# A change to a kernel

A Trainium2 kernel in raw Bass. Each change is traced through the code before it is run; then its result is given, and at the end why.

## The inputs

From the reference program:

~~~python
kernel_name = 'mk_conv_seq_d1_conv_nchw256_70c581'
~~~

The reference program's inputs, by name, type and shape:

~~~text
x: float32 [8, 256, 160, 160]
L0_conv_fusion_w: float32 [256, 1024]
L0_conv_fusion_b: float32 [256]
L0_conv_bn1_g: float32 [256]
L0_conv_bn1_b: float32 [256]
L0_conv_bn1_m: float32 [256]
L0_conv_bn1_v: float32 [256]
L0_conv_sa_w: float32 [1, 2, 7, 7]
L0_conv_ca_w1: float32 [16, 256]
L0_conv_ca_w2: float32 [256, 16]
L0_conv_proj_w: float32 [1024, 256]
L0_conv_proj_b: float32 [1024]
L0_conv_bn2_g: float32 [1024]
L0_conv_bn2_b: float32 [1024]
L0_conv_bn2_m: float32 [1024]
L0_conv_bn2_v: float32 [1024]
~~~

## The kernel

This version passes the check below.

~~~python
from contextlib import ExitStack
import concourse.bass as bass
from concourse import mybir
F32 = mybir.dt.float32
F32R = mybir.dt.float32r
BF16 = mybir.dt.bfloat16
ALU = mybir.AluOpType
ACT = mybir.ActivationFunctionType
AX = mybir.AxisListType
P = 128
EPS = 1e-5
ROWS = 5
LAG = 21
RING = 24
CHUNK = 4
STRAIGHT = 6
def haar_block(nc, x, fusion_w, fusion_b, bn1_g, bn1_b, bn1_m, bn1_v, sa_w, ca_w1, ca_w2,
               proj_w, proj_b, bn2_g, bn2_b, bn2_m, bn2_v, out):
    B, C, H, W = x.shape
    H2, W2 = H // 2, W // 2
    CT = C // P
    TILES = H2 // ROWS
    NT = B * TILES
    PX = ROWS * W2
    XP = 4 * PX
    NCH = TILES // CHUNK
    CPX = CHUNK * PX
    HID = ca_w1.shape[0]
    OC = proj_w.shape[0]
    NB = OC // P
    KS = sa_w.shape[2]
    PAD = KS // 2
    HP = H2 + 2 * PAD
    NK = 2 * KS
    assert C == 2 * P and H2 * W2 == TILES * PX and PX <= 512 and H2 <= P and W2 == H2
    assert TILES % CHUNK == 0 and RING % CHUNK == 0 and RING > LAG + 1 and LAG == TILES + 5
    x_v = x.rearrange("b (i p) h w -> b i p (h w)", p=P)
    out_v = out.rearrange("b (i p) h w -> b i p (h w)", p=P)
    sig_dram = nc.dram_tensor("sig_scratch", [1, H2 * W2], F32, kind="Internal").ap()
    with ExitStack() as ctx:
        def sb(name, shape, dt=F32):
            return ctx.enter_context(nc.sbuf_tensor(name, shape, dt))
        def sem(name):
            return ctx.enter_context(nc.semaphore(name))
        fused = sb("fused", [P, CT, RING * PX])
        xin = sb("xin", [P, 2, CT, XP])
        xre = sb("xre", [P, 2, CT, XP])
        wf = sb("wf", [P, CT, 4, C])
        wp_hi = sb("wp_hi", [P, CT, OC], F32R)
        wp_lo = sb("wp_lo", [P, CT, OC], F32R)
        y_hi = sb("y_hi", [P, 2, CT, PX], F32R)
        y_lo = sb("y_lo", [P, 2, CT, PX], F32R)
        relu = sb("relu", [P, 2, PX])
        sd = sb("sd", [P, 2, 2 * PX])
        cell = sb("cell", [P, XP])
        mx = sb("mx", [P, 2, PX])
        sm = sb("sm", [P, 2, PX])
        sigb = sb("sigb", [P, 2, CPX])
        junk = sb("junk", [P, CPX], BF16)
        maps = sb("maps", [W2, 2, HP])
        band = sb("band", [W2, NK, W2])
        sig = sb("sig", [H2, W2])
        ident = sb("ident", [P, P])
        ones = sb("ones", [P, 2])
        eye_pad = sb("eye_pad", [W2, W2 + 2 * PAD])
        taps = sb("taps", [W2, NK * KS])
        mlp_w = sb("mlp_w", [P, 4, P])
        v1 = sb("v1", [P, 5, CT])
        v2 = sb("v2", [P, 5, NB])
        t1 = sb("t1", [P, 4, CT + NB])
        bias1 = t1[:, 3, 0:CT]
        bias2 = t1[:, 3, CT:CT + NB]
        nbias2 = sb("nbias2", [P, NB])
        both = sb("both", [P, 2, CT])
        part = sb("part", [P, 2, CT, NCH])
        pool = sb("pool", [P, CT, 2])
        hid = sb("hid", [P, 2])
        logit = sb("logit", [P, CT])
        ch = sb("ch", [P, CT])
        stage = xre[:, :, :, :].rearrange("p a b c -> p (a b c)")
        fw = stage[:, 0:CT * 4 * C].rearrange("p (t q c) -> p t q c", t=CT, q=4)
        fh = stage[:, 8 * C:8 * C + CT * 4 * C].rearrange("p (t q c) -> p t q c", t=CT, q=4)
        pw = stage[:, 16 * C:16 * C + NB * C].rearrange("p (t c) -> p t c", t=NB)
        tmp = cell[:, 0:4 * C].rearrange("p (q c) -> p q c", q=4)
        tmp2 = sigb[:, :, :].rearrange("p a b -> p (a b)")[:, 0:4 * C].rearrange("p (q c) -> p q c", q=4)
        m1 = xin[:, 1, 0, 0:C]
        m2 = xin[:, 1, 1, 0:CT * P].rearrange("p (t h) -> p t h", t=CT)
        pp = [ctx.enter_context(nc.psum_tensor(f"pp{j}", [P, 512], F32)) for j in range(4)]
        pf = [ctx.enter_context(nc.psum_tensor(f"pf{j}", [P, 512], F32)) for j in range(2)]
        pm = ctx.enter_context(nc.psum_tensor("pm", [P, 1024], F32))
        MEANS = 640
        w_landed = sem("w_landed")
        v_landed = sem("v_landed")
        mlp_landed = sem("mlp_landed")
        taps_landed = sem("taps_landed")
        m_zero = sem("m_zero")
        ident_ready = sem("ident_ready")
        pool_mem = sem("pool_mem")
        ones_ready = sem("ones_ready")
        var_ready = sem("var_ready")
        root_ready = sem("root_ready")
        dve_step = sem("dve_step")
        fh_ready = sem("fh_ready")
        pw_ready = sem("pw_ready")
        wf_psum = sem("wf_psum")
        wf_ready = sem("wf_ready")
        wp_psum = sem("wp_psum")
        wphi_ready = sem("wphi_ready")
        wplo_ready = sem("wplo_ready")
        mlp_psum = sem("mlp_psum")
        mlp_ready = sem("mlp_ready")
        bias_ready = sem("bias_ready")
        band_pass = sem("band_pass")
        x_landed = [[sem(f"x_landed{p}{i}") for i in range(CT)] for p in range(2)]
        x_used0 = sem("x_used0")
        f_psum = sem("f_psum")
        f_ready = sem("f_ready")
        mx_ready = sem("mx_ready")
        sm_ready = sem("sm_ready")
        t_psum = sem("t_psum")
        map_ready = sem("map_ready")
        conv_psum = sem("conv_psum")
        sig_ready = sem("sig_ready")
        sig_stored = sem("sig_stored")
        sigb_landed = [sem(f"sigb_landed{p}") for p in range(2)]
        mult_done = sem("mult_done")
        cmax_done = sem("cmax_done")
        csum_done = sem("csum_done")
        pool_ready = sem("pool_ready")
        hid_psum = sem("hid_psum")
        hid_ready = sem("hid_ready")
        logit_psum = sem("logit_psum")
        logit_ready = sem("logit_ready")
        ch_ready = sem("ch_ready")
        hi_ready = sem("hi_ready")
        lo_ready = sem("lo_ready")
        p_psum = sem("p_psum")
        r_ready = sem("r_ready")
        sd_ready = sem("sd_ready")
        cell_ready = sem("cell_ready")
        add_done = sem("add_done")
        xre_landed = [[sem(f"xre_landed{p}{i}") for i in range(CT)] for p in range(2)]
        stored = [[sem(f"stored{p}{i}") for i in range(CT)] for p in range(2)]
        LL, LH, HL, HH = range(4)
        def need(eng, s, value):
            if isinstance(value, int) and value <= 0:
                return
            eng.wait_ge(s, value)
        class Slot:
            def __init__(self, n, h, u, first, last, t=None):
                self.n, self.h, self.u, self.t = n, h, u, t
                self.m = (TILES // 2) * n + h
                self.k = 2 * self.m + u
                self.a = last < NT
                self.turn = first >= 1 and last - 1 < NT
                self.c = first >= LAG
                self.c_next = first + 1 >= LAG and last + 1 - LAG < NT
                self.load_next = last + 1 < NT
                self.kc = self.k - LAG
                self.pc = 1 - u
                self.mc = self.m + (u - LAG) // 2
                self.kn = self.kc + 1
                self.pn = u
                self.mn = self.m + (u + 1 - LAG) // 2
                self.nb = n - 1
                self.mc_prev = self.m + (u - 1 - LAG) // 2
                self.c_is_first = first == LAG
                self.k_is_first = first + 1 == LAG
                self.b_is_first = first == TILES
                self.b = t if t is not None and t < 5 and first >= TILES and last < NT + TILES else None
            def tile(self, lag):
                t = 2 * self.h + self.u - lag
                if self.t is None:
                    return (self.n, t) if lag <= 1 else (self.n - 1, t + TILES)
                back = 0
                while t < 0:
                    t, back = t + TILES, back + 1
                while t >= TILES:
                    t, back = t - TILES, back - 1
                return self.n - back, t
        def slots(eng, body):
            def straight(n, ts, n_first=None, n_last=None):
                n_first, n_last = (n, n) if n_first is None else (n_first, n_last)
                for t in ts:
                    body(Slot(n, t // 2, t % 2, n_first * TILES + t, n_last * TILES + t, t))
            def looped(n, t0, n_first=None, n_last=None):
                n_first, n_last = (n, n) if n_first is None else (n_first, n_last)
                with eng.Fori(t0 // 2, TILES // 2 - 1) as h:
                    for u in range(2):
                        body(Slot(n, h, u, n_first * TILES + t0, n_last * TILES + TILES - 3))
                straight(n, range(TILES - 2, TILES), n_first, n_last)
            straight(0, range(2))
            looped(0, 2)
            straight(1, range(STRAIGHT))
            looped(1, STRAIGHT)
            with eng.Fori(2, B - 1) as n:
                straight(n, range(STRAIGHT), 2, B - 2)
                looped(n, STRAIGHT, 2, B - 2)
            for n in (B - 1, B):
                straight(n, range(STRAIGHT))
                looped(n, STRAIGHT)
            straight(B + 1, range(LAG - TILES))
        def ring(k, count=1):
            return bass.ds((k % RING) * PX, count * PX)
        block = ctx.enter_context(nc.Block())
        @block.sync
        def _(sp):
            sp.dma_start(fw, fusion_w.rearrange("(t p) (q c) -> p t q c", p=P, q=4)).then_inc(w_landed, 16)
            with nc.allow_non_contiguous_dma(reason="per-channel vectors"):
                for i, v in enumerate((fusion_b, bn1_g, bn1_b, bn1_m, bn1_v)):
                    sp.dma_start(v1[:, i, :], v.rearrange("(t p) -> p t", p=P)).then_inc(v_landed, 16)
            for i in range(CT):
                sp.dma_start(xin[:, 0, i, :], x_v[0, i, :, 0:XP]).then_inc(x_landed[0][i], 16)
            with nc.allow_non_contiguous_dma(reason="per-channel vectors"):
                for i, v in enumerate((proj_b, bn2_g, bn2_b, bn2_m, bn2_v)):
                    sp.dma_start(v2[:, i, :], v.rearrange("(t p) -> p t", p=P)).then_inc(v_landed, 16)
            sp.dma_start(pw, proj_w.rearrange("(t p) c -> p t c", p=P)).then_inc(w_landed, 16)
            sp.wait_ge(m_zero, 2)
            sp.dma_start(m1[0:HID, :], ca_w1).then_inc(mlp_landed, 16)
            with nc.allow_non_contiguous_dma(reason="short rows"):
                sp.dma_start(m2[:, :, 0:HID], ca_w2.rearrange("(t p) h -> p t h", p=P)).then_inc(mlp_landed, 16)
            sp.dma_start(taps[:, :], sa_w.rearrange("o m y x -> o (m y x)").to_broadcast([W2, NK * KS])
                         ).then_inc(taps_landed, 16)
            sp.wait_ge(mlp_psum, 1)
            def load_x(s, i):
                b, t = s.tile(-1)
                sp.dma_start(xin[:, 1 - s.u, i, :], x_v[b, i, :, bass.ds(t * XP, XP)]
                             ).then_inc(x_landed[1 - s.u][i], 16)
            def load_residual(s, i):
                b, t = s.tile(LAG - 1)
                need(sp, stored[s.pn][i], 16 * s.mn)
                sp.dma_start(xre[:, s.pn, i, :], x_v[b, i, :, bass.ds(t * XP, XP)]
                             ).then_inc(xre_landed[s.pn][i], 16)
            def store(lag, par, i, s, g):
                b, t = s.tile(lag)
                sp.wait_ge(add_done, g + 1)
                sp.dma_start(out_v[b, i, :, bass.ds(t * XP, XP)], xre[:, par, i, :]
                             ).then_inc(stored[par][i], 16)
            def load_sig(s, c):
                sp.dma_start(sigb[:, c % 2, :], sig_dram[:, c * CPX:(c + 1) * CPX].to_broadcast([P, CPX])
                             ).then_inc(sigb_landed[c % 2], 16)
            def body(s):
                if s.load_next:
                    need(sp, x_used0, s.k)
                    load_x(s, 0)
                    need(sp, f_psum, CT * s.k)
                    load_x(s, 1)
                if s.b == 1:
                    need(sp, mult_done, 2 * NCH * s.nb)
                    sp.wait_ge(sig_ready, s.nb + 1)
                    sp.dma_start(sig_dram.rearrange("o (h w) -> (o h) w", w=W2), sig[:, :]
                                 ).then_inc(sig_stored, 16)
                    sp.wait_ge(sig_stored, 16 * (s.nb + 1))
                    load_sig(s, 0)
                    load_sig(s, 1)
                if s.b in (2, 3):
                    sp.wait_ge(mult_done, 2 * NCH * s.nb + 2 * (s.b - 1))
                    load_sig(s, s.b)
                if s.c_next:
                    if s.k_is_first:
                        sp.wait_ge(wplo_ready, 4)
                        sp.wait_ge(wp_psum, 4)
                    load_residual(s, 0)
                if s.c and not s.c_is_first:
                    store(LAG + 1, s.pn, 1, s, 2 * s.kc - 1)
                if s.c:
                    store(LAG, s.pc, 0, s, 2 * s.kc)
                if s.c_next:
                    load_residual(s, 1)
            slots(sp, body)
            sp.wait_ge(add_done, 2 * NT)
            sp.dma_start(out_v[B - 1, 1, :, (TILES - 1) * XP:], xre[:, (NT - 1) % 2, 1, :]
                         ).then_inc(stored[(NT - 1) % 2][1], 16)
            for p in range(2):
                for i in range(CT):
                    sp.wait_ge(stored[p][i], 16 * (NT // 2))
        @block.gpsimd
        def _(gp):
            nc.gpsimd.memset(xin[:, 1, 0, 0:C], 0.0).then_inc(m_zero, 1)
            nc.gpsimd.memset(xin[:, 1, 1, 0:CT * P], 0.0).then_inc(m_zero, 1)
            nc.gpsimd.memset(ident[:, :], 0.0).then_inc(pool_mem, 1)
            nc.gpsimd.memset(eye_pad[:, :], 0.0).then_inc(pool_mem, 1)
            nc.gpsimd.memset(maps[:, :, :], 0.0).then_inc(ones_ready, 1)
            nc.gpsimd.memset(ones[:, :], 1.0).then_inc(ones_ready, 1)
            gp.wait_ge(pool_mem, 2)
            nc.gpsimd.affine_select(out=ident[:, :], in_=ident[:, :], compare_op=ALU.not_equal, fill=1.0,
                                    base=0, pattern=[[-1, P]], channel_multiplier=1).then_inc(ident_ready, 1)
            nc.gpsimd.affine_select(out=eye_pad[:, :], in_=eye_pad[:, :], compare_op=ALU.not_equal, fill=1.0,
                                    base=PAD, pattern=[[-1, W2 + 2 * PAD]], channel_multiplier=1
                                    ).then_inc(ident_ready, 1)
            def body(s):
                if s.turn:
                    gp.wait_ge(f_ready, CT * s.k)
                    need(gp, t_psum, s.k - 2)
                    par = 1 - s.u
                    f0 = fused[:, 0, ring(s.k - 1 + RING)]
                    f1 = fused[:, 1, ring(s.k - 1 + RING)]
                    nc.gpsimd.tensor_tensor(sm[:, par, :], f0, f1, ALU.add).then_inc(sm_ready, 1)
                for c in {1: (0,), 2: (1, 2), 3: (3,)}.get(s.b, ()):
                    gp.wait_ge(sigb_landed[c % 2], 16 * (2 * s.nb + c // 2 + 1))
                    for i in range(CT):
                        f = fused[:, i, ring(TILES * s.nb + CHUNK * c, CHUNK)]
                        nc.gpsimd.tensor_tensor(f, f, sigb[:, c % 2, :], ALU.mult).then_inc(mult_done, 1)
            slots(gp, body)
        @block.tensor
        def _(pe):
            pe.wait_ge(ident_ready, 1)
            pe.wait_ge(fh_ready, 8)
            for q in range(4):
                for i in range(CT):
                    for o in range(CT):
                        mm = pe.transpose(pp[q][:, (i * CT + o) * P:(i * CT + o + 1) * P],
                                          fh[:, o, q, i * P:(i + 1) * P], ident[:, :])
                mm.then_inc(wf_psum, 1)
            pe.wait_ge(pw_ready, 1)
            for q in range(4):
                bank = pf[q] if q < 2 else pm[:, (q - 2) * 512:(q - 1) * 512]
                for o in range(4):
                    mm = pe.transpose(bank[:, o * P:(o + 1) * P],
                                      pw[:, (q % 2) * 4 + o, (q // 2) * P:(q // 2 + 1) * P], ident[:, :])
                mm.then_inc(wp_psum, 1)
            pe.wait_ge(mlp_landed, 32)
            pe.wait_ge(wf_ready, 1)
            for i in range(CT):
                pe.transpose(pp[0][:, i * P:(i + 1) * P], m1[:, i * P:(i + 1) * P], ident[:, :])
            for i in range(CT):
                mm = pe.transpose(pp[0][:, (CT + i) * P:(CT + i + 1) * P], m2[:, i, :], ident[:, :])
            mm.then_inc(mlp_psum, 1)
            pe.wait_ge(wf_ready, 4)
            pe.wait_ge(wplo_ready, 4)
            pe.wait_ge(mlp_ready, 1)
            pe.wait_ge(ones_ready, 2)
            def project(s, i):
                g = 2 * s.kc + i
                for n, j in enumerate((LH, LL, HH, HL)):
                    if j in (LH, HH):
                        need(pe, r_ready, 2 * g - 1 + n // 2)
                    else:
                        need(pe, sd_ready, 4 * g - 2 + n - 1)
                    cols = slice(j * C + i * P, j * C + (i + 1) * P)
                    for kt in range(CT):
                        for m, (w, y) in enumerate(((wp_hi, y_hi), (wp_lo, y_hi), (wp_hi, y_lo))):
                            mm = pe.matmul(pp[j][:, 0:PX], w[:, kt, cols], y[:, s.pc, kt, :],
                                           start=(kt == 0 and m == 0), stop=(kt == CT - 1 and m == 2))
                    mm.then_inc(p_psum, 1)
            def fusion(s, i):
                pe.wait_ge(x_landed[s.u][i], 16 * (s.m + 1))
                xs = xin[:, s.u, i, :].rearrange("p (y r w s) -> p y r w s", r=2, w=W2, s=2)
                for q in range(4):
                    for o in range(CT):
                        if i == 0 and q == 0:
                            need(pe, f_ready, CT * (s.k - 1) + o + 1)
                        mm = pe.matmul(pf[o][:, 0:PX].rearrange("p (y w) -> p y w", w=W2),
                                       wf[:, i, q, o * P:(o + 1) * P], xs[:, :, q // 2, :, q % 2],
                                       start=(i == 0 and q == 0), stop=(i == CT - 1 and q == 3))
                        if i == 0 and q == 3 and o == CT - 1:
                            mm.then_inc(x_used0, 1)
                        if i == CT - 1 and q == 3:
                            mm.then_inc(f_psum, 1)
            def body(s):
                if s.a:
                    fusion(s, 0)
                if s.turn:
                    pe.wait_ge(mx_ready, s.k)
                    pe.wait_ge(sm_ready, s.k)
                    need(pe, map_ready, 2 * (s.k - 1))
                    if s.b == 1:
                        pe.wait_ge(sig_ready, s.nb + 1)
                    if s.t == 5:
                        need(pe, logit_ready, s.nb + 1)
                    par = 1 - s.u
                    for r in range(ROWS):
                        pe.transpose(pm[0:W2, r * P:(r + 1) * P], mx[:, par, r * W2:(r + 1) * W2], ident[:, :])
                    for r in range(ROWS):
                        mm = pe.matmul(pm[0:W2, MEANS + r:MEANS + r + 1], sm[:, par, r * W2:(r + 1) * W2],
                                       ones[:, 0:1], start=True, stop=True)
                    mm.then_inc(t_psum, 1)
                if s.c:
                    pe.wait_ge(lo_ready, CT * (s.kc + 1))
                    project(s, 0)
                if s.a:
                    fusion(s, 1)
                if s.b == 4:
                    pe.wait_ge(pool_ready, 2 * (s.nb + 1))
                    if s.turn:
                        pe.wait_ge(map_ready, 2 * s.k)
                    for i in range(CT):
                        mm = pe.matmul(pm[:, 0:2], mlp_w[:, i, :], pool[:, i, :],
                                       start=(i == 0), stop=(i == CT - 1))
                    mm.then_inc(hid_psum, 1)
                if s.c:
                    project(s, 1)
                if s.b == 0:
                    pe.wait_ge(map_ready, 2 * s.k)
                    if s.b_is_first:
                        pe.wait_ge(band_pass, KS * NK)
                    for j in range(NK):
                        mm = pe.matmul(pm[0:H2, 0:W2], maps[:, j // KS, j % KS:j % KS + H2], band[:, j, :],
                                       start=(j == 0), stop=(j == NK - 1))
                    mm.then_inc(conv_psum, 1)
                if s.b == 4:
                    pe.wait_ge(hid_ready, s.nb + 1)
                    for i in range(CT):
                        mm = pe.matmul(pm[:, 512 + 2 * i:514 + 2 * i], mlp_w[:, CT + i, :], hid[:, :],
                                       start=True, stop=True)
                    mm.then_inc(logit_psum, 1)
            slots(pe, body)
        @block.scalar
        def _(act):
            act.wait_ge(var_ready, 2)
            nc.scalar.activation(t1[:, 1, :], t1[:, 0, :], ACT.Sqrt).then_inc(root_ready, 1)
            for q in range(4):
                act.wait_ge(wf_psum, q + 1)
                nc.scalar.activation(wf[:, :, q, :], pp[q][:, :].rearrange("p (i o) -> p i o", i=CT),
                                     ACT.Copy).then_inc(wf_ready, 1)
            for q in range(4):
                act.wait_ge(wp_psum, q + 1)
                bank = pf[q][:, :] if q < 2 else pm[:, (q - 2) * 512:(q - 1) * 512]
                nc.scalar.activation(wp_hi[:, q // 2, (q % 2) * 512:(q % 2 + 1) * 512], bank,
                                     ACT.Copy).then_inc(wphi_ready, 1)
            act.wait_ge(mlp_psum, 1)
            nc.scalar.activation(mlp_w[:, :, :].rearrange("p a b -> p (a b)"), pp[0][:, :],
                                 ACT.Copy).then_inc(mlp_ready, 1)
            act.wait_ge(bias_ready, 3)
            def relus(s, i):
                g = 2 * s.kc + i
                for n, j in enumerate((LH, HH)):
                    act.wait_ge(p_psum, 4 * g + 1 + 2 * n)
                    need(act, sd_ready, 4 * g)
                    nc.scalar.activation(relu[:, n, :], pp[j][:, 0:PX], ACT.Relu,
                                         bias=bias2[:, j * CT + i:j * CT + i + 1]).then_inc(r_ready, 1)
            def upper(s):
                need(act, p_psum, 8 * s.kc)
                for i in range(CT):
                    nc.scalar.activation(y_hi[:, s.pn, i, :], fused[:, i, ring(s.kn + RING)], ACT.Copy,
                                         scale=ch[:, i:i + 1]).then_inc(hi_ready, 1)
            def body(s):
                if s.b == 1:
                    act.wait_ge(conv_psum, s.nb + 1)
                    need(act, sig_stored, 16 * s.nb)
                    nc.scalar.activation(sig[:, :], pm[0:H2, 0:W2], ACT.Sigmoid).then_inc(sig_ready, 1)
                if s.c:
                    relus(s, 0)
                if s.c_next and s.b != 4:
                    upper(s)
                for c in {2: (0,), 3: (1, 2), 4: (3,)}.get(s.b, ()):
                    act.wait_ge(mult_done, CT * (NCH * s.nb + c + 1))
                    need(act, pool_ready, 2 * s.nb)
                    for i in range(CT):
                        need(act, csum_done, CT * (NCH * s.nb + c) + i)
                        nc.scalar.activation(junk[:, :], fused[:, i, ring(TILES * s.nb + CHUNK * c, CHUNK)],
                                             ACT.Copy, scale=1.0 / (H2 * W2),
                                             accum_out=part[:, 0, i, c:c + 1]).then_inc(csum_done, 1)
                if s.b == 4:
                    act.wait_ge(hid_psum, s.nb + 1)
                    nc.scalar.activation(hid[:, :], pm[:, 0:2], ACT.Relu).then_inc(hid_ready, 1)
                if s.a:
                    for o in range(CT):
                        act.wait_ge(f_psum, CT * s.k + o + 1)
                        nc.scalar.activation(fused[:, o, ring(s.k)], pf[o][:, 0:PX], ACT.Relu,
                                             bias=bias1[:, o:o + 1]).then_inc(f_ready, 1)
                if s.c:
                    relus(s, 1)
                if s.b == 4:
                    act.wait_ge(logit_ready, s.nb + 1)
                    nc.scalar.activation(ch[:, :], logit[:, :], ACT.Sigmoid).then_inc(ch_ready, 1)
                    act.wait_ge(ch_ready, s.nb + 1)
                    upper(s)
            slots(act, body)
        @block.vector
        def _(dve):
            steps = [0]
            def link(ins):
                steps[0] += 1
                ins.then_inc(dve_step, 1)
                dve.wait_ge(dve_step, steps[0])
            dve.wait_ge(v_landed, 160)
            nc.vector.tensor_scalar(t1[:, 0, 0:CT], v1[:, 4, :], EPS, None, ALU.add).then_inc(var_ready, 1)
            nc.vector.tensor_scalar(t1[:, 0, CT:], v2[:, 4, :], EPS, None, ALU.add).then_inc(var_ready, 1)
            dve.wait_ge(var_ready, 2)
            dve.wait_ge(root_ready, 1)
            link(nc.vector.reciprocal(t1[:, 2, :], t1[:, 1, :]))
            link(nc.vector.tensor_tensor(t1[:, 2, :], t1[:, 2, :], t1[:, 0, :], ALU.mult))
            link(nc.vector.scalar_tensor_tensor(t1[:, 1, :], t1[:, 1, :], 0.0, t1[:, 2, :], ALU.add, ALU.add))
            link(nc.vector.tensor_scalar(t1[:, 1, :], t1[:, 1, :], 0.5, None, ALU.mult))
            link(nc.vector.reciprocal(t1[:, 2, :], t1[:, 1, :]))
            for v, cols in ((v1, slice(0, CT)), (v2, slice(CT, CT + NB))):
                link(nc.vector.tensor_tensor(t1[:, 2, cols], t1[:, 2, cols], v[:, 1, :], ALU.mult))
                link(nc.vector.tensor_tensor(t1[:, 3, cols], v[:, 0, :], v[:, 3, :], ALU.subtract))
                link(nc.vector.tensor_tensor(t1[:, 3, cols], t1[:, 3, cols], t1[:, 2, cols], ALU.mult))
                link(nc.vector.tensor_tensor(t1[:, 3, cols], t1[:, 3, cols], v[:, 2, :], ALU.add))
            link(nc.vector.tensor_scalar(t1[:, 2, :], t1[:, 2, :], 0.5, None, ALU.mult))
            dve.wait_ge(w_landed, 16)
            for o in range(CT):
                w = tmp if o == 0 else tmp2
                link(nc.vector.tensor_scalar(w[:, :, :], fw[:, o, :, :], t1[:, 2, o:o + 1], None, ALU.mult))
                for j in range(2):
                    nc.vector.tensor_tensor(fw[:, o, 2 * j, :], w[:, 2 * j, :], w[:, 2 * j + 1, :], ALU.add)
                    ins = nc.vector.tensor_tensor(fw[:, o, 2 * j + 1, :], w[:, 2 * j, :], w[:, 2 * j + 1, :],
                                                  ALU.subtract)
                link(ins)
                for r in range(2):
                    nc.vector.tensor_tensor(fh[:, o, 2 * r, :], fw[:, o, r, :], fw[:, o, 2 + r, :], ALU.add
                                            ).then_inc(fh_ready, 1)
                    ins = nc.vector.tensor_tensor(fh[:, o, 2 * r + 1, :], fw[:, o, r, :], fw[:, o, 2 + r, :],
                                                  ALU.subtract)
                    ins.then_inc(fh_ready, 1)
            dve.wait_ge(w_landed, 32)
            for t in range(NB):
                ins = nc.vector.tensor_scalar(pw[:, t, :], pw[:, t, :], t1[:, 2, CT + t:CT + t + 1], None, ALU.mult)
            ins.then_inc(pw_ready, 1)
            link(nc.vector.tensor_scalar(bias2, bias2, 0.5, None, ALU.mult))
            nc.vector.tensor_scalar(nbias2[:, :], bias2, -1.0, None, ALU.mult).then_inc(bias_ready, 1)
            ll, hl = bias2[:, LL * CT:LL * CT + CT], bias2[:, HL * CT:HL * CT + CT]
            nc.vector.tensor_tensor(both[:, 0, :], ll, hl, ALU.add).then_inc(bias_ready, 1)
            nc.vector.tensor_tensor(both[:, 1, :], ll, hl, ALU.subtract).then_inc(bias_ready, 1)
            dve.wait_ge(bias_ready, 3)
            for q in range(4):
                dve.wait_ge(wphi_ready, q + 1)
                bank = pf[q][:, :] if q < 2 else pm[:, (q - 2) * 512:(q - 1) * 512]
                cols = slice((q % 2) * 512, (q % 2 + 1) * 512)
                nc.vector.tensor_tensor(wp_lo[:, q // 2, cols], bank, wp_hi[:, q // 2, cols].bitcast(F32),
                                        ALU.subtract).then_inc(wplo_ready, 1)
            dve.wait_ge(taps_landed, 16)
            dve.wait_ge(ident_ready, 2)
            for dx in range(KS):
                if dx:
                    dve.wait_ge(band_pass, NK * dx)
                for j in range(NK):
                    tap = taps[:, j * KS + dx:j * KS + dx + 1]
                    eye = eye_pad[:, dx:dx + W2]
                    if dx == 0:
                        ins = nc.vector.tensor_scalar(band[:, j, :], eye, tap, None, ALU.mult)
                    else:
                        ins = nc.vector.scalar_tensor_tensor(band[:, j, :], eye, tap, band[:, j, :],
                                                             ALU.mult, ALU.add)
                    ins.then_inc(band_pass, 1)
            def butterflies(s, i):
                g = 2 * s.kc + i
                for n, j in enumerate((LL, HL)):
                    dve.wait_ge(p_psum, 4 * g + 2 + 2 * n)
                    dve.wait_ge(r_ready, 2 * g + 1 + n)
                    rows = sd[:, n, :].rearrange("p (y r w) -> p y r w", r=2, w=W2)
                    p = pp[j][:, 0:PX].rearrange("p (y w) -> p y w", w=W2)
                    q = relu[:, n, :].rearrange("p (y w) -> p y w", w=W2)
                    need(dve, cell_ready, 2 * g)
                    low = nbias2[:, j * CT + i:j * CT + i + 1]
                    nc.vector.scalar_tensor_tensor(rows[:, :, 0, :], p, low, q, ALU.max, ALU.add
                                                   ).then_inc(sd_ready, 1)
                    nc.vector.scalar_tensor_tensor(rows[:, :, 1, :], p, low, q, ALU.max, ALU.subtract
                                                   ).then_inc(sd_ready, 1)
            def cells(s, i):
                g = 2 * s.kc + i
                dve.wait_ge(sd_ready, 4 * (g + 1))
                need(dve, add_done, g)
                px = cell[:, :].rearrange("p (y w c) -> p y w c", w=W2, c=2)
                s0 = sd[:, 0, :].rearrange("p (y w) -> p y w", w=W2)
                s1 = sd[:, 1, :].rearrange("p (y w) -> p y w", w=W2)
                for c, op in enumerate((ALU.add, ALU.subtract)):
                    nc.vector.scalar_tensor_tensor(px[:, :, :, c], s0, both[:, c, i:i + 1], s1, ALU.add, op
                                                   ).then_inc(cell_ready, 1)
            def residual(mc, par, i, g):
                dve.wait_ge(xre_landed[par][i], 16 * (mc + 1))
                dve.wait_ge(cell_ready, 2 * (g + 1))
                nc.vector.tensor_tensor(xre[:, par, i, :], xre[:, par, i, :], cell[:, :], ALU.add
                                        ).then_inc(add_done, 1)
            def lower(s):
                dve.wait_ge(hi_ready, CT * (s.kn + 1))
                for i in range(CT):
                    nc.vector.scalar_tensor_tensor(y_lo[:, s.pn, i, :], fused[:, i, ring(s.kn + RING)],
                                                   ch[:, i:i + 1], y_hi[:, s.pn, i, :].bitcast(F32),
                                                   ALU.mult, ALU.subtract).then_inc(lo_ready, 1)
            def body(s):
                if s.turn:
                    dve.wait_ge(f_ready, CT * s.k)
                    need(dve, t_psum, s.k - 2)
                    nc.vector.tensor_tensor(mx[:, 1 - s.u, :], fused[:, 0, ring(s.k - 1 + RING)],
                                            fused[:, 1, ring(s.k - 1 + RING)], ALU.max).then_inc(mx_ready, 1)
                for c in {2: (0,), 3: (1, 2), 4: (3,)}.get(s.b, ()):
                    dve.wait_ge(mult_done, CT * (NCH * s.nb + c + 1))
                    nc.vector.tensor_reduce(part[:, 1, :, c], fused[:, :, ring(TILES * s.nb + CHUNK * c, CHUNK)],
                                            AX.X, ALU.max).then_inc(cmax_done, 1)
                if s.b == 4:
                    dve.wait_ge(csum_done, CT * NCH * (s.nb + 1))
                    dve.wait_ge(cmax_done, NCH * (s.nb + 1))
                    nc.vector.tensor_reduce(pool[:, :, 0], part[:, 0, :, :], AX.X, ALU.add).then_inc(pool_ready, 1)
                    nc.vector.tensor_reduce(pool[:, :, 1], part[:, 1, :, :], AX.X, ALU.max).then_inc(pool_ready, 1)
                if s.c:
                    butterflies(s, 0)
                    if not s.c_is_first:
                        residual(s.mc_prev, s.pn, 1, 2 * s.kc - 1)
                    cells(s, 0)
                if s.turn:
                    dve.wait_ge(t_psum, s.k)
                    _, t = s.tile(1)
                    nc.vector.tensor_reduce(maps[:, 1, bass.ds(t * ROWS + PAD, ROWS)],
                                            pm[0:W2, 0:ROWS * P].rearrange("p (r c) -> p r c", r=ROWS),
                                            AX.X, ALU.max).then_inc(map_ready, 1)
                    nc.vector.tensor_scalar(maps[:, 0, bass.ds(t * ROWS + PAD, ROWS)],
                                            pm[0:W2, MEANS:MEANS + ROWS], 1.0 / C, None, ALU.mult
                                            ).then_inc(map_ready, 1)
                if s.c_next and s.b != 4:
                    lower(s)
                if s.c:
                    butterflies(s, 1)
                    residual(s.mc, s.pc, 0, 2 * s.kc)
                    cells(s, 1)
                if s.b == 4:
                    dve.wait_ge(logit_psum, s.nb + 1)
                    nc.vector.tensor_reduce(logit[:, :], pm[:, 512:516].rearrange("p (i v) -> p i v", i=CT),
                                            AX.X, ALU.add).then_inc(logit_ready, 1)
                    lower(s)
            slots(dve, body)
            residual(NT // 2 - 1, (NT - 1) % 2, 1, 2 * NT - 1)
_INS = ["x"] + ["L0_conv_" + n for n in (
    "fusion_w", "fusion_b", "bn1_g", "bn1_b", "bn1_m", "bn1_v", "sa_w", "ca_w1", "ca_w2",
    "proj_w", "proj_b", "bn2_g", "bn2_b", "bn2_m", "bn2_v")]
def kernel(**inputs):
    import numpy as _np
    import concourse.bacc as _bacc
    from concourse import mybir as _mybir
    from concourse.bass_utils import run_bass_kernel_spmd as _run
    nc = _bacc.Bacc("TRN2", target_bir_lowering=False, num_devices=1, dynamic_dma_scratch_size=1024)
    arrays, args = {}, []
    for name in _INS:
        a = _np.ascontiguousarray(inputs[name])
        arrays[f"in_{name}_dram"] = a
        args.append(nc.dram_tensor(f"in_{name}_dram", a.shape, _mybir.dt.from_np(a.dtype), kind="ExternalInput").ap())
    shape = inputs["x"].shape
    args.append(nc.dram_tensor("out_0_dram", shape, _mybir.dt.float32, kind="ExternalOutput").ap())
    haar_block(nc, *args)
    r = _run(nc, [arrays], core_ids=[0])
    return r.results[0]["out_0_dram"]
~~~

## The check

Each version is built for the chip and then run in the instruction-level simulator with its race detector on. The run must end, and the outputs must be finite and agree with the reference within bounds. A version can fail by a data race, a semaphore race, a deadlock, NaN or inf, wrong values, a read of memory that it has not written, or a refusal by the build. The simulator fills memory that was never written with NaN and refuses most reads of bytes that still belong to an earlier tile.

## Change 1, to the kernel above

~~~diff
--- before.py
+++ after.py
@@ -12,7 +12,7 @@
 ROWS = 5
 LAG = 21
 RING = 24
-CHUNK = 4
+CHUNK = 2
 STRAIGHT = 6
 def haar_block(nc, x, fusion_w, fusion_b, bn1_g, bn1_b, bn1_m, bn1_v, sa_w, ca_w1, ca_w2,
                proj_w, proj_b, bn2_g, bn2_b, bn2_m, bn2_v, out):
@@ -43,9 +43,12 @@
         def sem(name):
             return ctx.enter_context(nc.semaphore(name))
         fused = sb("fused", [P, CT, RING * PX])
-        xin = sb("xin", [P, 2, CT, XP])
+        xin = sb("xin", [P, CT, XP])
+        x_hi = sb("x_hi", [P, CT, XP], F32R)
+        x_lo = sb("x_lo", [P, CT, XP], F32R)
         xre = sb("xre", [P, 2, CT, XP])
-        wf = sb("wf", [P, CT, 4, C])
+        wf_hi = sb("wf_hi", [P, CT, 4, C], F32R)
+        wf_lo = sb("wf_lo", [P, CT, 4, C], F32R)
         wp_hi = sb("wp_hi", [P, CT, OC], F32R)
         wp_lo = sb("wp_lo", [P, CT, OC], F32R)
         y_hi = sb("y_hi", [P, 2, CT, PX], F32R)
@@ -83,8 +86,8 @@
         pw = stage[:, 16 * C:16 * C + NB * C].rearrange("p (t c) -> p t c", t=NB)
         tmp = cell[:, 0:4 * C].rearrange("p (q c) -> p q c", q=4)
         tmp2 = sigb[:, :, :].rearrange("p a b -> p (a b)")[:, 0:4 * C].rearrange("p (q c) -> p q c", q=4)
-        m1 = xin[:, 1, 0, 0:C]
-        m2 = xin[:, 1, 1, 0:CT * P].rearrange("p (t h) -> p t h", t=CT)
+        m1 = mx[:, 0, 0:C]
+        m2 = mx[:, 1, 0:CT * P].rearrange("p (t h) -> p t h", t=CT)
         pp = [ctx.enter_context(nc.psum_tensor(f"pp{j}", [P, 512], F32)) for j in range(4)]
         pf = [ctx.enter_context(nc.psum_tensor(f"pf{j}", [P, 512], F32)) for j in range(2)]
         pm = ctx.enter_context(nc.psum_tensor("pm", [P, 1024], F32))
@@ -103,7 +106,8 @@
         fh_ready = sem("fh_ready")
         pw_ready = sem("pw_ready")
         wf_psum = sem("wf_psum")
-        wf_ready = sem("wf_ready")
+        wfhi_ready = sem("wfhi_ready")
+        wflo_ready = sem("wflo_ready")
         wp_psum = sem("wp_psum")
         wphi_ready = sem("wphi_ready")
         wplo_ready = sem("wplo_ready")
@@ -111,7 +115,9 @@
         mlp_ready = sem("mlp_ready")
         bias_ready = sem("bias_ready")
         band_pass = sem("band_pass")
-        x_landed = [[sem(f"x_landed{p}{i}") for i in range(CT)] for p in range(2)]
+        x_landed = [sem(f"x_landed{i}") for i in range(CT)]
+        xhi_ready = [sem(f"xhi_ready{i}") for i in range(CT)]
+        xlo_ready = [sem(f"xlo_ready{i}") for i in range(CT)]
         x_used0 = sem("x_used0")
         f_psum = sem("f_psum")
         f_ready = sem("f_ready")
@@ -165,6 +171,8 @@
                 self.nb = n - 1
                 self.mc_prev = self.m + (u - 1 - LAG) // 2
                 self.c_is_first = first == LAG
+                self.c_after_a = first == NT
+                self.residual_prev = LAG < first and (last < NT or first == NT)
                 self.k_is_first = first + 1 == LAG
                 self.b_is_first = first == TILES
                 self.b = t if t is not None and t < 5 and first >= TILES and last < NT + TILES else None
@@ -202,6 +210,14 @@
             straight(B + 1, range(LAG - TILES))
         def ring(k, count=1):
             return bass.ds((k % RING) * PX, count * PX)
+        def x_lower(eng, ops, k, i):
+            eng.wait_ge(xhi_ready[i], k + 1)
+            ops.tensor_tensor(x_lo[:, i, :], xin[:, i, :], x_hi[:, i, :].bitcast(F32), ALU.subtract
+                              ).then_inc(xlo_ready[i], 1)
+        def residual(eng, ops, mc, par, i, g):
+            eng.wait_ge(xre_landed[par][i], 16 * (mc + 1))
+            eng.wait_ge(cell_ready, 2 * (g + 1))
+            ops.tensor_tensor(xre[:, par, i, :], xre[:, par, i, :], cell[:, :], ALU.add).then_inc(add_done, 1)
         block = ctx.enter_context(nc.Block())
         @block.sync
         def _(sp):
@@ -210,7 +226,7 @@
                 for i, v in enumerate((fusion_b, bn1_g, bn1_b, bn1_m, bn1_v)):
                     sp.dma_start(v1[:, i, :], v.rearrange("(t p) -> p t", p=P)).then_inc(v_landed, 16)
             for i in range(CT):
-                sp.dma_start(xin[:, 0, i, :], x_v[0, i, :, 0:XP]).then_inc(x_landed[0][i], 16)
+                sp.dma_start(xin[:, i, :], x_v[0, i, :, 0:XP]).then_inc(x_landed[i], 16)
             with nc.allow_non_contiguous_dma(reason="per-channel vectors"):
                 for i, v in enumerate((proj_b, bn2_g, bn2_b, bn2_m, bn2_v)):
                     sp.dma_start(v2[:, i, :], v.rearrange("(t p) -> p t", p=P)).then_inc(v_landed, 16)
@@ -221,11 +237,10 @@
                 sp.dma_start(m2[:, :, 0:HID], ca_w2.rearrange("(t p) h -> p t h", p=P)).then_inc(mlp_landed, 16)
             sp.dma_start(taps[:, :], sa_w.rearrange("o m y x -> o (m y x)").to_broadcast([W2, NK * KS])
                          ).then_inc(taps_landed, 16)
-            sp.wait_ge(mlp_psum, 1)
             def load_x(s, i):
                 b, t = s.tile(-1)
-                sp.dma_start(xin[:, 1 - s.u, i, :], x_v[b, i, :, bass.ds(t * XP, XP)]
-                             ).then_inc(x_landed[1 - s.u][i], 16)
+                sp.wait_ge(xlo_ready[i], s.k + 1)
+                sp.dma_start(xin[:, i, :], x_v[b, i, :, bass.ds(t * XP, XP)]).then_inc(x_landed[i], 16)
             def load_residual(s, i):
                 b, t = s.tile(LAG - 1)
                 need(sp, stored[s.pn][i], 16 * s.mn)
@@ -239,11 +254,13 @@
             def load_sig(s, c):
                 sp.dma_start(sigb[:, c % 2, :], sig_dram[:, c * CPX:(c + 1) * CPX].to_broadcast([P, CPX])
                              ).then_inc(sigb_landed[c % 2], 16)
+            def reload(s, c):
+                if c is not None:
+                    sp.wait_ge(mult_done, CT * (NCH * s.nb + c - 1))
+                    load_sig(s, c)
             def body(s):
                 if s.load_next:
-                    need(sp, x_used0, s.k)
                     load_x(s, 0)
-                    need(sp, f_psum, CT * s.k)
                     load_x(s, 1)
                 if s.b == 1:
                     need(sp, mult_done, 2 * NCH * s.nb)
@@ -253,9 +270,7 @@
                     sp.wait_ge(sig_stored, 16 * (s.nb + 1))
                     load_sig(s, 0)
                     load_sig(s, 1)
-                if s.b in (2, 3):
-                    sp.wait_ge(mult_done, 2 * NCH * s.nb + 2 * (s.b - 1))
-                    load_sig(s, s.b)
+                reload(s, {2: 2, 3: 5}.get(s.b))
                 if s.c_next:
                     if s.k_is_first:
                         sp.wait_ge(wplo_ready, 4)
@@ -263,8 +278,10 @@
                     load_residual(s, 0)
                 if s.c and not s.c_is_first:
                     store(LAG + 1, s.pn, 1, s, 2 * s.kc - 1)
+                reload(s, {2: 3, 3: 6}.get(s.b))
                 if s.c:
                     store(LAG, s.pc, 0, s, 2 * s.kc)
+                reload(s, {2: 4, 3: 7}.get(s.b))
                 if s.c_next:
                     load_residual(s, 1)
             slots(sp, body)
@@ -276,8 +293,8 @@
                     sp.wait_ge(stored[p][i], 16 * (NT // 2))
         @block.gpsimd
         def _(gp):
-            nc.gpsimd.memset(xin[:, 1, 0, 0:C], 0.0).then_inc(m_zero, 1)
-            nc.gpsimd.memset(xin[:, 1, 1, 0:CT * P], 0.0).then_inc(m_zero, 1)
+            nc.gpsimd.memset(m1, 0.0).then_inc(m_zero, 1)
+            nc.gpsimd.memset(mx[:, 1, 0:CT * P], 0.0).then_inc(m_zero, 1)
             nc.gpsimd.memset(ident[:, :], 0.0).then_inc(pool_mem, 1)
             nc.gpsimd.memset(eye_pad[:, :], 0.0).then_inc(pool_mem, 1)
             nc.gpsimd.memset(maps[:, :, :], 0.0).then_inc(ones_ready, 1)
@@ -296,12 +313,19 @@
                     f0 = fused[:, 0, ring(s.k - 1 + RING)]
                     f1 = fused[:, 1, ring(s.k - 1 + RING)]
                     nc.gpsimd.tensor_tensor(sm[:, par, :], f0, f1, ALU.add).then_inc(sm_ready, 1)
-                for c in {1: (0,), 2: (1, 2), 3: (3,)}.get(s.b, ()):
-                    gp.wait_ge(sigb_landed[c % 2], 16 * (2 * s.nb + c // 2 + 1))
+                for c in {1: (0, 1), 2: (2, 3, 4), 3: (5, 6, 7)}.get(s.b, ()):
+                    gp.wait_ge(sigb_landed[c % 2], 16 * (NCH // 2 * s.nb + c // 2 + 1))
                     for i in range(CT):
                         f = fused[:, i, ring(TILES * s.nb + CHUNK * c, CHUNK)]
                         nc.gpsimd.tensor_tensor(f, f, sigb[:, c % 2, :], ALU.mult).then_inc(mult_done, 1)
+                if s.load_next and s.c:
+                    x_lower(gp, nc.gpsimd, s.k + 1, 1)
+                if s.c and not s.a:
+                    if not s.c_after_a:
+                        residual(gp, nc.gpsimd, s.mc_prev, s.pn, 1, 2 * s.kc - 1)
+                    residual(gp, nc.gpsimd, s.mc, s.pc, 0, 2 * s.kc)
             slots(gp, body)
+            residual(gp, nc.gpsimd, NT // 2 - 1, (NT - 1) % 2, 1, 2 * NT - 1)
         @block.tensor
         def _(pe):
             pe.wait_ge(ident_ready, 1)
@@ -320,13 +344,13 @@
                                       pw[:, (q % 2) * 4 + o, (q // 2) * P:(q // 2 + 1) * P], ident[:, :])
                 mm.then_inc(wp_psum, 1)
             pe.wait_ge(mlp_landed, 32)
-            pe.wait_ge(wf_ready, 1)
+            pe.wait_ge(wflo_ready, 1)
             for i in range(CT):
                 pe.transpose(pp[0][:, i * P:(i + 1) * P], m1[:, i * P:(i + 1) * P], ident[:, :])
             for i in range(CT):
                 mm = pe.transpose(pp[0][:, (CT + i) * P:(CT + i + 1) * P], m2[:, i, :], ident[:, :])
             mm.then_inc(mlp_psum, 1)
-            pe.wait_ge(wf_ready, 4)
+            pe.wait_ge(wflo_ready, 4)
             pe.wait_ge(wplo_ready, 4)
             pe.wait_ge(mlp_ready, 1)
             pe.wait_ge(ones_ready, 2)
@@ -344,15 +368,17 @@
                                            start=(kt == 0 and m == 0), stop=(kt == CT - 1 and m == 2))
                     mm.then_inc(p_psum, 1)
             def fusion(s, i):
-                pe.wait_ge(x_landed[s.u][i], 16 * (s.m + 1))
-                xs = xin[:, s.u, i, :].rearrange("p (y r w s) -> p y r w s", r=2, w=W2, s=2)
+                pe.wait_ge(xlo_ready[i], s.k + 1)
+                xh, xl = (v[:, i, :].rearrange("p (y r w s) -> p y r w s", r=2, w=W2, s=2) for v in (x_hi, x_lo))
                 for q in range(4):
                     for o in range(CT):
                         if i == 0 and q == 0:
                             need(pe, f_ready, CT * (s.k - 1) + o + 1)
-                        mm = pe.matmul(pf[o][:, 0:PX].rearrange("p (y w) -> p y w", w=W2),
-                                       wf[:, i, q, o * P:(o + 1) * P], xs[:, :, q // 2, :, q % 2],
-                                       start=(i == 0 and q == 0), stop=(i == CT - 1 and q == 3))
+                        for m, (w, v) in enumerate(((wf_hi, xh), (wf_lo, xh), (wf_hi, xl))):
+                            mm = pe.matmul(pf[o][:, 0:PX].rearrange("p (y w) -> p y w", w=W2),
+                                           w[:, i, q, o * P:(o + 1) * P], v[:, :, q // 2, :, q % 2],
+                                           start=(i == 0 and q == 0 and m == 0),
+                                           stop=(i == CT - 1 and q == 3 and m == 2))
                         if i == 0 and q == 3 and o == CT - 1:
                             mm.then_inc(x_used0, 1)
                         if i == CT - 1 and q == 3:
@@ -407,12 +433,18 @@
             slots(pe, body)
         @block.scalar
         def _(act):
+            def x_upper(k, i):
+                act.wait_ge(x_landed[i], 16 * (k + 1))
+                need(act, *((x_used0, k) if i == 0 else (f_psum, CT * k)))
+                nc.scalar.activation(x_hi[:, i, :], xin[:, i, :], ACT.Copy).then_inc(xhi_ready[i], 1)
             act.wait_ge(var_ready, 2)
             nc.scalar.activation(t1[:, 1, :], t1[:, 0, :], ACT.Sqrt).then_inc(root_ready, 1)
             for q in range(4):
                 act.wait_ge(wf_psum, q + 1)
-                nc.scalar.activation(wf[:, :, q, :], pp[q][:, :].rearrange("p (i o) -> p i o", i=CT),
-                                     ACT.Copy).then_inc(wf_ready, 1)
+                nc.scalar.activation(wf_hi[:, :, q, :], pp[q][:, :].rearrange("p (i o) -> p i o", i=CT),
+                                     ACT.Copy).then_inc(wfhi_ready, 1)
+            for i in range(CT):
+                x_upper(0, i)
             for q in range(4):
                 act.wait_ge(wp_psum, q + 1)
                 bank = pf[q][:, :] if q < 2 else pm[:, (q - 2) * 512:(q - 1) * 512]
@@ -441,9 +473,11 @@
                     nc.scalar.activation(sig[:, :], pm[0:H2, 0:W2], ACT.Sigmoid).then_inc(sig_ready, 1)
                 if s.c:
                     relus(s, 0)
+                if s.load_next:
+                    x_upper(s.k + 1, 0)
                 if s.c_next and s.b != 4:
                     upper(s)
-                for c in {2: (0,), 3: (1, 2), 4: (3,)}.get(s.b, ()):
+                for c in {2: (0, 1), 3: (2, 3, 4), 4: (5, 6, 7)}.get(s.b, ()):
                     act.wait_ge(mult_done, CT * (NCH * s.nb + c + 1))
                     need(act, pool_ready, 2 * s.nb)
                     for i in range(CT):
@@ -461,6 +495,8 @@
                                              bias=bias1[:, o:o + 1]).then_inc(f_ready, 1)
                 if s.c:
                     relus(s, 1)
+                if s.load_next:
+                    x_upper(s.k + 1, 1)
                 if s.b == 4:
                     act.wait_ge(logit_ready, s.nb + 1)
                     nc.scalar.activation(ch[:, :], logit[:, :], ACT.Sigmoid).then_inc(ch_ready, 1)
@@ -505,6 +541,10 @@
                     ins = nc.vector.tensor_tensor(fh[:, o, 2 * r + 1, :], fw[:, o, r, :], fw[:, o, 2 + r, :],
                                                   ALU.subtract)
                     ins.then_inc(fh_ready, 1)
+            for q in range(4):
+                dve.wait_ge(wfhi_ready, q + 1)
+                nc.vector.tensor_tensor(wf_lo[:, :, q, :], pp[q][:, :].rearrange("p (i o) -> p i o", i=CT),
+                                        wf_hi[:, :, q, :].bitcast(F32), ALU.subtract).then_inc(wflo_ready, 1)
             dve.wait_ge(w_landed, 32)
             for t in range(NB):
                 ins = nc.vector.tensor_scalar(pw[:, t, :], pw[:, t, :], t1[:, 2, CT + t:CT + t + 1], None, ALU.mult)
@@ -521,6 +561,8 @@
                 cols = slice((q % 2) * 512, (q % 2 + 1) * 512)
                 nc.vector.tensor_tensor(wp_lo[:, q // 2, cols], bank, wp_hi[:, q // 2, cols].bitcast(F32),
                                         ALU.subtract).then_inc(wplo_ready, 1)
+            for i in range(CT):
+                x_lower(dve, nc.vector, 0, i)
             dve.wait_ge(taps_landed, 16)
             dve.wait_ge(ident_ready, 2)
             for dx in range(KS):
@@ -559,11 +601,6 @@
                 for c, op in enumerate((ALU.add, ALU.subtract)):
                     nc.vector.scalar_tensor_tensor(px[:, :, :, c], s0, both[:, c, i:i + 1], s1, ALU.add, op
                                                    ).then_inc(cell_ready, 1)
-            def residual(mc, par, i, g):
-                dve.wait_ge(xre_landed[par][i], 16 * (mc + 1))
-                dve.wait_ge(cell_ready, 2 * (g + 1))
-                nc.vector.tensor_tensor(xre[:, par, i, :], xre[:, par, i, :], cell[:, :], ALU.add
-                                        ).then_inc(add_done, 1)
             def lower(s):
                 dve.wait_ge(hi_ready, CT * (s.kn + 1))
                 for i in range(CT):
@@ -576,7 +613,7 @@
                     need(dve, t_psum, s.k - 2)
                     nc.vector.tensor_tensor(mx[:, 1 - s.u, :], fused[:, 0, ring(s.k - 1 + RING)],
                                             fused[:, 1, ring(s.k - 1 + RING)], ALU.max).then_inc(mx_ready, 1)
-                for c in {2: (0,), 3: (1, 2), 4: (3,)}.get(s.b, ()):
+                for c in {2: (0, 1), 3: (2, 3, 4), 4: (5, 6, 7)}.get(s.b, ()):
                     dve.wait_ge(mult_done, CT * (NCH * s.nb + c + 1))
                     nc.vector.tensor_reduce(part[:, 1, :, c], fused[:, :, ring(TILES * s.nb + CHUNK * c, CHUNK)],
                                             AX.X, ALU.max).then_inc(cmax_done, 1)
@@ -587,8 +624,8 @@
                     nc.vector.tensor_reduce(pool[:, :, 1], part[:, 1, :, :], AX.X, ALU.max).then_inc(pool_ready, 1)
                 if s.c:
                     butterflies(s, 0)
-                    if not s.c_is_first:
-                        residual(s.mc_prev, s.pn, 1, 2 * s.kc - 1)
+                    if s.residual_prev:
+                        residual(dve, nc.vector, s.mc_prev, s.pn, 1, 2 * s.kc - 1)
                     cells(s, 0)
                 if s.turn:
                     dve.wait_ge(t_psum, s.k)
@@ -601,17 +638,21 @@
                                             ).then_inc(map_ready, 1)
                 if s.c_next and s.b != 4:
                     lower(s)
+                if s.load_next:
+                    x_lower(dve, nc.vector, s.k + 1, 0)
                 if s.c:
                     butterflies(s, 1)
-                    residual(s.mc, s.pc, 0, 2 * s.kc)
+                    if s.a:
+                        residual(dve, nc.vector, s.mc, s.pc, 0, 2 * s.kc)
                     cells(s, 1)
+                if s.load_next and not s.c:
+                    x_lower(dve, nc.vector, s.k + 1, 1)
                 if s.b == 4:
                     dve.wait_ge(logit_psum, s.nb + 1)
                     nc.vector.tensor_reduce(logit[:, :], pm[:, 512:516].rearrange("p (i v) -> p i v", i=CT),
                                             AX.X, ALU.add).then_inc(logit_ready, 1)
                     lower(s)
             slots(dve, body)
-            residual(NT // 2 - 1, (NT - 1) % 2, 1, 2 * NT - 1)
 _INS = ["x"] + ["L0_conv_" + n for n in (
     "fusion_w", "fusion_b", "bn1_g", "bn1_b", "bn1_m", "bn1_v", "sa_w", "ca_w1", "ca_w2",
     "proj_w", "proj_b", "bn2_g", "bn2_b", "bn2_m", "bn2_v")]
~~~

### Trace

1. Hunks, in order.
- CHUNK 4→2: NCH, CPX, `sigb`, `junk`, `part`.
- `xin` loses its parity axis; `x_hi`, `x_lo`, `wf_hi`, `wf_lo` are new F32R buffers.
- `m1`, `m2` move from `xin` to `mx`.
- Semaphores: `wf_ready` becomes `wfhi_ready`/`wflo_ready`; `x_landed` is per half; `xhi_ready`, `xlo_ready` are new.
- Slot gains `c_after_a`, `residual_prev`.
- `x_lower` and `residual` become shared functions taking an engine.
- SP: the `mlp_psum` wait goes; `load_x` waits on `xlo_ready`; `reload` calls are spread between stores.
- GpSimd: memsets of `mx`, eight chunks, `x_lower` for half 1, tail residuals.
- PE: three-term fusion. ACT: `x_upper`. DVE: `wf_lo`, `x_lower`, fewer residuals.

2. Shapes. `LAG == TILES + 5` gives TILES=16. With W2 == H2 and ROWS=5, H2=W2=80, PX=400, XP=1600, NCH=8, CPX=800. The asserts on CHUNK hold (16%2, 24%2). `tmp2` needs 1024 of 1600 columns; `m1` and `m2` need 256 of 400.

3. Does SBUF hold it? Bytes per partition, with OC=1024 and KS taken as 7: fused 76800, xin/x_hi/x_lo 38400, xre 25600, wf 16384, wp 16384, y 12800, relu 3200, sd 6400, cell 6400, mx+sm 6400, sigb 6400, junk 1600, maps 688, band 4480, sig 320, ident 512, ones 8, eye_pad 344, taps 392, mlp_w 2048, the rest about 576. The sum is 226136. The Trainium skill gives 224 KiB active, 229376, less descriptor scratch, here set to 1024: 228352. About 2.2 KB remains, enough for small alignment pads.

4. Startup. ACT writes `wf_hi` from `pp[q]`; DVE waits `wfhi_ready, q + 1` and then reads the same bank, so the two do not meet there. PE rewrites `pp[0]` only after `pe.wait_ge(wflo_ready, 1)`. `x_upper(0, i)` waits `x_landed[i]` 16; `x_lower(0, i)` waits `xhi_ready[i]` 1. DVE's `wf_lo` precedes `pw_ready`, and PE's wf transposes precede its `pw_ready` wait, so no cycle appears.

5. Is `mx` overwritten while it holds `m1`? The first DVE write is in slot 1, `dve.wait_ge(f_ready, CT * s.k)`; ACT gives that after waiting on `mlp_psum` and `f_psum`. The removed SP wait protected only the old `xin` alias.

6. Main x pipeline, slot k. SP loads half i after `xlo_ready[i]` ≥ k+1, so both readers of `xin` have finished. ACT overwrites `x_hi[0]` after `x_used0` ≥ k+1 and `x_hi[1]` after `f_psum` ≥ 2(k+1). `x_lo` follows through `xhi_ready`. Slot 0: SP waits 1, loads tile 1, ACT waits `x_landed` 32. At slot NT-1 `load_next` is false, so no extra tile is loaded.

7. Two engines increment `xlo_ready[1]`: DVE through slot 20 (`not s.c`), GpSimd from slot 21. GpSimd's increment for tile 22 waits for `f_psum` of tile 21 through ACT, and PE's fusion of tile 21 needed DVE's increment. The order is closed.

8. `fusion` operands: `wf_hi`, `wf_lo`, `x_hi`, `x_lo` are all F32R and the output is a 400-column fp32 bank. `start` is set only at m=0 of the first term, `stop` at m=2 of the last; `mm` after the m loop is the last matmul, so `x_used0` covers all three.

9. Sigmoid chunks in an ordinary image (n<B). `reload(s, c)` waits for c-1 chunks multiplied, which includes c-2, the previous user of that buffer. At t=2 GpSimd needs chunks 2, 3, 4; SP issues them around the two stores, which wait on `add_done`. Here `s.a` holds, so DVE supplies `add_done` by `residual_prev` and `residual(dve, ... 2 * s.kc)`. DVE at t=2 waits on chunks 0 and 1 only, done at GpSimd's t=1. PE's `fusion(s, 1)` uses `xlo_ready[1]` from the previous slot. SP therefore passes its stores and GpSimd proceeds. For the first image s.c is false and no stores stand in the way.

10. Last image, n=B. Slot t=0 is NT: `first == NT`, so DVE does the previous residual, and GpSimd does g=2kc, with no chunks in that slot. Slot NT+1: SP issues `load_sig` 0 and 1 in the `s.b == 1` branch, before its stores; GpSimd multiplies chunks 0 and 1, then does its two residuals. This slot completes.

11. Slot NT+2 has b=2 (`last < NT + TILES`), `s.c` true, `s.a` false, kc=NT-19. Can GpSimd finish chunks 2, 3, 4 before its residuals? Its code order is the `for c in {... 2: (2, 3, 4) ...}` loop, then `residual(gp, ..., 2 * s.kc - 1)`.
- SP: `reload(s, 2)` passes with chunk 0 done. Then `load_residual(s, 0)`, then `store(LAG + 1, s.pn, 1, s, 2 * s.kc - 1)`, which does `sp.wait_ge(add_done, g + 1)`: 2kc = 2NT-38. Only after that comes `reload(s, {2: 3, 3: 6}...)`.
- `add_done` at this point is 2NT-39. The missing increment is g=2kc-1. DVE does not do it: `residual_prev` needs `last < NT or first == NT`, and both are NT+2.
- GpSimd would do it, but chunk 3 first waits `sigb_landed[1]` ≥ 16·(4·nb+2). Loads on that semaphore so far: four per earlier image, plus chunk 1 of this one, 16·(4·nb+1). The next is SP's `reload(s, 3)`.
SP waits on GpSimd's residual; GpSimd waits on SP's reload. Another increment of either semaphore does not exist.

12. Could the GpSimd residual have run in slot NT+1? There it does g=2kc'-1 and g=2kc' with kc'=NT-20, so the half-1 residual 2kc'+1 is left for NT+2. DVE is also held: `cells(s, 0)` needs `add_done` ≥ 2kc. The cycle stands on every schedule, whatever B is.

13. Forecast. No earlier race or unwritten read was found; the space fits. The certain fault is the cycle at slot NT+2 between SP's `store(LAG + 1, ...)` and GpSimd's wait for chunk 3. The run is expected to stop in deadlock during the last image's chunk multiplies.

Verdict before the run: it deadlocks (chance of passing: 3 in 100).

### Result

The version deadlocked.

~~~text
DeadlockException: Deadlock detected!
simulate(): machine quiescent with 13 timeline(s) still parked — deadlock:
  Core 0: PL waits for SP, SP waits for PL.
  The program has branches, so an instruction said to be still to come may never run.
  Core 0: PL is stuck at I-2137 (TensorTensor, kernel.py:320): sigb_landed1 (Sem140) is 464 and must be >= 480. SP I-1115 (DMACopy, kernel.py:255) would add 16, but comes 1 instruction after I-1113, where SP is stuck; 2 more instructions would add to it.
  Core 0: SP is stuck at I-1113 (DMACopy, kernel.py:252): add_done (Sem156) is 217 and must be >= 218. PL I-2144 (TensorTensor, kernel.py:220) would add 1, but comes 5 instructions after I-2137, where PL is stuck; 26 more i
~~~

## Trying a fix

Step 11 found this cycle: PL needs sigb_landed1 at 480, has 464; SP needs add_done at 218, has 217. Chunks 2, 3, 4 all precede GpSimd's residual, so SP must issue all three reloads before its stores; moving only chunk 3's leaves chunk 4 blocked. Slot NT+3 likewise.

~~~diff
--- before.py
+++ after.py
@@ -272,4 +272,6 @@
                     load_sig(s, 1)
                 reload(s, {2: 2, 3: 5}.get(s.b))
+                reload(s, {2: 3, 3: 6}.get(s.b))
+                reload(s, {2: 4, 3: 7}.get(s.b))
                 if s.c_next:
                     if s.k_is_first:
@@ -279,8 +281,6 @@
                 if s.c and not s.c_is_first:
                     store(LAG + 1, s.pn, 1, s, 2 * s.kc - 1)
-                reload(s, {2: 3, 3: 6}.get(s.b))
                 if s.c:
                     store(LAG, s.pc, 0, s, 2 * s.kc)
-                reload(s, {2: 4, 3: 7}.get(s.b))
                 if s.c_next:
                     load_residual(s, 1)
~~~

At t=2 and t=3 each reload waits only for chunks that GpSimd reaches before its residuals, so the stores then receive add_done. Each reload still follows the multiply that used its buffer, and semaphore totals stay unchanged. Ordinary images now hold SP's stores behind those multiplies, which need only earlier slots' work. The remaining risk is a race or deadlock in the tail that the first fault hid; none was found. Chance of passing: 87 in 100.

The patched version passed the check.

The pass confirms that all three reloads before the stores cure the cycle; the patched version was not run on a chip. It gives up the part of the change that spread reloads between stores: at t=2 and t=3 of every image after the first, SP's stores now also wait behind the multiplies of further chunks; in the first image's slots there are no stores. The multiplies do not need only earlier slots' work, as the try says: those of chunks 2 and 5 also need loads that SP issues in the same slot, but these come ahead of the stores and of the waits for those multiplies. The pair at t=2 and the pair at t=3 were tested together, so neither is proven alone. No other reload has to move, since chunks 0 and 1 already load before the stores.

## Why change 1 failed

The rule comes from the code: each engine's stream holds later instructions behind an unmet wait, so no load that GpSimd needs ahead of its residual may stand behind SP's wait for that residual. Before the change DVE did every addition, and SP's single reload in each of these slots preceded the stores. A chip would hang too (not run): the Trainium skill's page on debugging hangs names unsatisfiable semaphore waits as a cause.

The trace in hindsight. The trace's forecast was right. Step 11 decided it: both parked waits and the DVE condition that skips the addition are there.

Step 11 has one false sentence: "Another increment of either semaphore does not exist." The message counts 2 more instructions for `sigb_landed1` (the code gives chunks 5 and 7), and later residuals would add to `add_done`. They lie behind the parked instructions, so the conclusion stands.

Step 3's sum of 226136 recounts, but KS as 7 and OC as 1024 are not printed as such. The pass of the patched version, with the same buffers, settles that the space fits.

To carry over. When work is moved to another engine for only some slots, list in those slots what that engine waits for ahead of the moved work, and check that none of it is issued behind a wait for the moved work's own increment.
